# A change to a kernel

A Trainium2 kernel in raw Bass. Each change is traced through the code before it is run; then its result is given, and at the end why.

## The inputs

From the reference program:

~~~python
kernel_name = 'mk_pixart_resid_d4_seqx_r8_c10e00'
~~~

The reference program's inputs, by name, type and shape:

~~~text
x: float32 [64, 64, 128]
ctx_1024: float32 [64, 64, 128]
condB_tau: float32 [64]
fside_BxS2_0: float32 [64, 64]
condB_pt: float32 [64]
_lenS2: int32 [64]
L0_xcond_Wq: float32 [128, 128]
L0_xcond_bq: float32 [128]
L0_xcond_Wk: float32 [128, 128]
L0_xcond_bk: float32 [128]
L0_xcond_Wv: float32 [128, 128]
L0_xcond_bv: float32 [128]
L0_xcond_Wo: float32 [128, 128]
L0_xcond_bo: float32 [128]
L0_ffn_g_info: float32 [12, 2, 128]
L0_ffn_W_qkv: float32 [128, 384]
L0_ffn_W_proj: float32 [128, 128]
L0_ffn_b_proj: float32 [128]
L1_xcond_Wq: float32 [128, 128]
L1_xcond_bq: float32 [128]
L1_xcond_Wk: float32 [128, 128]
L1_xcond_bk: float32 [128]
L1_xcond_Wv: float32 [128, 128]
L1_xcond_bv: float32 [128]
L1_xcond_Wo: float32 [128, 128]
L1_xcond_bo: float32 [128]
L1_ffn_Wg: float32 [128, 8]
L1_ffn_We: float32 [128, 128]
L1_ffn_be: float32 [128]
L2_xcond_W_a: float32 [128, 128]
L2_xcond_W_c: float32 [128, 256]
L2_ffn_gate_w: float32 [128, 8]
L2_ffn_sh_gate: float32 [128, 256]
L2_ffn_sh_up: float32 [128, 256]
L2_ffn_sh_down: float32 [256, 128]
L2_ffn_rt_gate: float32 [8, 128, 256]
L2_ffn_rt_up: float32 [8, 128, 256]
L2_ffn_rt_down: float32 [8, 256, 128]
L3_xcond_Wq: float32 [128, 128]
L3_xcond_bq: float32 [128]
L3_xcond_Wk: float32 [128, 128]
L3_xcond_bk: float32 [128]
L3_xcond_Wv: float32 [128, 128]
L3_xcond_bv: float32 [128]
L3_xcond_Wo: float32 [128, 128]
L3_xcond_bo: float32 [128]
L3_ffn_Wr: float32 [8, 128]
L3_ffn_br: float32 [8]
L3_ffn_W1: float32 [8, 512, 128]
L3_ffn_b1: float32 [8, 512]
L3_ffn_W2: float32 [8, 128, 512]
L3_ffn_b2: float32 [8, 128]
~~~

## The kernel

This version passes the check below. Parts that the changes do not touch are left out, as marked.

~~~python
from contextlib import ExitStack
import numpy as np
import concourse.bass as bass
from concourse import mybir
from concourse.alu_op_type import AluOpType as ALU
ACT = mybir.ActivationFunctionType
AX = mybir.AxisListType
F32 = mybir.dt.float32
BF16 = mybir.dt.bfloat16
I32 = mybir.dt.int32
U32 = mybir.dt.uint32
B, S, D = 64, 64, 128
H, E = 16, 8
G = H // 2
TOK = B * S
TILES = TOK // 128
CHUNK = 512
CHUNKS = TOK // CHUNK
TPC = CHUNK // 128
# ... lines 20 to 22 left out
NE = 8
# ... lines 24 to 26 left out
SLOTS = -(-(TOK // 128 + 8 - 1) // 4) * 4
TWO_ONES = float(np.array([0x3F803F80], np.uint32).view(np.float32)[0])
UNIT = 4
UNITS = B // UNIT
# ... lines 31 to 37 stand in the diff
for _n, _w in CST:
    CST_AT[_n] = CST_COLS
    CST_COLS += _w
def constants():
# ... lines 42 to 45 left out
    parts = {
# ... lines 47 to 49 left out
        "head4": head[:, None] % HPR == np.arange(HPR)[None, :],
# ... lines 51 to 59 stand in the diff
        "slot_no": np.arange(SLOTS)[None, :] + 0 * p[:, None],
        "row_no": 128 * (SLOTS + np.arange(TILES))[None, :] + p[:, None],
        "spare_row": 128 * np.arange(SLOTS)[None, :] + p[:, None],
    }
    return np.concatenate([parts[n] for n, _ in CST], axis=1).astype(np.float32)
def wait_reuse(eng, semaphore, value):
    if not isinstance(value, int) or value > 0:
        eng.wait_ge(semaphore, value)
def pipeline(eng, count, period, lag, step):
    first = -(-max(lag + 1, period) // period)
    for k in range(first * period):
        step(k, k // period, k % period, lambda l, k=k: k - l >= 0)
    with eng.Fori(first, count // period) as turn:
        for u in range(period):
            step(turn * period + u, turn, u, lambda l: True)
    for k in range(count, count + lag):
        step(k, k // period, k % period, lambda l, k=k: k - l < count)
def unrolled(count, lag, step):
    for k in range(count + lag):
        step(k, k // 2, k % 2, lambda l, k=k: 0 <= k - l < count)
def build(nc, a, out):
    ctx = ExitStack()
    with ctx:
        def sb(name, shape, dt=F32):
            return ctx.enter_context(nc.sbuf_tensor(name, shape, dt))
        def pb(name, banks):
            return ctx.enter_context(nc.psum_tensor(name, [128, 512 * banks], F32))
        def sem(name):
# ... lines 88 to 95 stand in the diff
        xd = [xd_all[:, i] for i in range(2)]
        cst = sb("cst", [128, CST_COLS])
        def const(name, rows=128):
            return cst[0:rows, CST_AT[name]:CST_AT[name] + dict(CST)[name]]
        ident = const("ident")
# ... lines 101 to 103 left out
        heads_rep = const("heads_rep")
        mean_h = const("mean_h")
# ... lines 106 to 111 stand in the diff
        slot_no = const("slot_no")
        row_no = const("row_no")
        spare_row = const("spare_row")
# ... lines 115 to 119 left out
        REG_ROWS = HPR * REG
# ... lines 121 to 125 left out
        stats = sb("stats", [128, TILES, 6])
# ... lines 127 to 133 stand in the diff
        tau_s = sb("tau_s", [128, B])
# ... lines 135 to 143 left out
        rt = sb("rt", [128, 4, NE, TILES])
# ... lines 145 to 150 left out
        logit = sb("logit", [128, NE, TILES])
        oh = sb("oh", [128, NE, TILES])
        o_rows, ots = [x[:, :, :].rearrange("p e t -> p (e t)") for x in (logit, oh)]
        mx = [sb(f"mx{i}", [128, G]) for i in range(2)]
        kbd = [P_t[:, CHUNK * i:CHUNK * i + CHUNK] for i in range(2)]
# ... lines 156 to 162 stand in the diff
        n2 = [kbd[0], kbd[1], Pt[0], Pt[1], Pr[0]]
        sq = [P_t[:, CHUNK * c:CHUNK * c + CHUNK] for c in range(4)] + [work[1][:, CHUNK * c:CHUNK * c + CHUNK] for c in range(4)]
        simr = th[0][0:CHUNKS, :]
        gate = sb("gate", [128, 4, TILES])
        guide_pad = gate[:, :, :].rearrange("p j t -> p (j t)")[:, 0:3 * H]
        ones128 = sb("ones128", [128, 128])
# ... lines 169 to 184 left out
        rw = sb("rw", [128, 2, NE])
        rb = sb("rb", [128, NE])
        dest = sb("dest", [128, TILES], U32)
        ei = sb("ei", [128, 2, NE], I32)
        ef = sb("ef", [128, 3, NE])
# ... lines 190 to 199 stand in the diff
        hb, hT, act2 = kbd, Pt, sc2
        b1r = maskR[0:3, :]
# ... lines 202 to 208 stand in the diff
        psT = pb("psT", 1)
        psY = pb("psY", 1)
        psS = [ps_sc[:, 512 * i:512 * i + 512] for i in range(2)]
        psP = [ps_sc[:, 1024 + 512 * i:1536 + 512 * i] for i in range(2)]
        psO = [ps_pt[:, 512 * i:512 * i + 512] for i in range(2)]
# ... lines 214 to 222 left out
        ROUTE_STEPS = 9
# ... lines 224 to 229 left out
        xn_ready = sem("xn_ready")
        xn_half = sem("xn_half")
        xt_in_psum = sem("xt_in_psum")
        xt_ready = sem("xt_ready")
# ... lines 234 to 245 left out
        scores_ready = sem("scores_ready")
# ... lines 247 to 259 left out
        slot_free = sem("slot_free")
        stored = sem("stored")
        w1f_loaded = sem("w1f_loaded")
        route_pe = sem("route_pe")
        logit_half = sem("logit_half")
        logit_ready = sem("logit_ready")
        y_kept = sem("y_kept")
        route_step = sem("route_step")
        route_act = sem("route_act")
        rank_ready = sem("rank_ready")
# ... lines 270 to 292 left out
        th_ready = sem("th_ready")
# ... lines 294 to 301 stand in the diff
        tiles_loaded = [sem(f"tiles_loaded{i}") for i in range(2)]
        rows_out = [sem(f"rows_out{i}") for i in range(2)]
        rows_back = [sem(f"rows_back{i}") for i in range(4)]
# ... lines 305 to 312 stand in the diff
        sh_hid = sem("sh_hid")
        sh_out = sem("sh_out")
        sh_added = sem("sh_added")
        e_turned = sem("e_turned")
        e_xT = sem("e_xT")
        e_hidden = sem("e_hidden")
        e_act = sem("e_act")
        e_h = sem("e_h")
# ... lines 321 to 325 left out
        b_rows = sem("b_rows")
# ... lines 327 to 332 stand in the diff
        sim_pe = sem("sim_pe")
# ... lines 334 to 355 left out
        units_before = [UNITS * l for l in range(5)]
        DELTA_ROWS, CLASS_ROWS = RG * 6, RG * 5
        SHARED_LN = [2, 3, 5, 6, 7]
        MOE = [(5, 256, SLOTS, 0), (7, 512, SLOTS, SLOTS)]
        def rows_of(dram, tile, n=1):
# ... lines 361 to 365 left out
        def _(sp):
# ... lines 367 to 388 left out
            for h in range(2):
                sp.dma_start(gcols[64 * h:64 * h + 64, 0, :], a["pt2"][h:h + 1, :].broadcast_to([64, TILES])).then_inc(l2_loaded, 16)
# ... lines 391 to 400 stand in the diff
                for h in range(2):
                    for j in range(3):
                        at = 32 * r + 3 * h + j
                        sp.dma_start(delta_r[at:at + 1, :].rearrange("o (p k) -> o p k", k=S),
                                     dlb[32 * h:32 * h + 32, j, :]).then_inc(rows_moved, 16)
# ... lines 406 to 411 stand in the diff
                for h in range(3):
                    src = clsb[:, h // 2, :].rearrange("c (p h k) -> c p h k", h=2, k=S)[:, :, h % 2, :]
                    sp.dma_start(class_r[32 * r + h:32 * r + h + 1, :].rearrange("o (c p k) -> o c p k", c=CHUNKS, k=S),
                                 src).then_inc(class_moved, 16)
# ... lines 416 to 421 stand in the diff
                sp.dma_start(maskR[j:j + 1, :].rearrange("o (t j k) -> o t j k", j=2, k=S)[:, :, j, :],
                             wmaskb_by_tile[j]).then_inc(win_rows, 16)
            sp.wait_ge(scores_ready, units_before[3])
            sp.dma_start(QT[:, 0:TOK].rearrange("p (t d) -> p t d", d=D),
                         a["ctx_1024"].rearrange("b s d -> (b s) d").rearrange("(t p) d -> p t d", p=128)).then_inc(ctx2_loaded, 16)
            def mixture(m):
# ... lines 428 to 441 left out
                else:
# ... lines 443 to 448 left out
                    for h in range(2):
# ... lines 450 to 452 left out
# ... lines 453 to 464 stand in the diff
                for q in range(4):
                    sp.dma_start(QT[:, 0:TOK].rearrange("p (t d) -> p t d", d=D)[:, 8 * q:8 * q + 8, :],
# ... lines 467 to 470 left out
            for q in range(4):
                sp.wait_ge(x_updated, TILES * 7 + 8 * q + 8)
                sp.dma_start(ov[:, 8 * q:8 * q + 8, :], X[:, 8 * q:8 * q + 8, :]).then_inc(stored, 16)
            sp.wait_ge(stored, 64)
        @block.gpsimd
# ... lines 476 to 482 stand in the diff
# ... lines 483 to 551 left out
            def keep_xt(k, turn, u, live):
# ... lines 553 to 555 left out
                pool.tensor_copy(xt2[u], xts[u][:, :]).then_inc(x2_copied, 1)
            pipeline(pool, CHUNKS, 2, 0, keep_xt)
            def mixture(m):
# ... lines 559 to 585 stand in the diff
                    pool.wait_ge(e_y, before + k + 1)
                    pool.sem_inc(slot_free, 1)
# ... lines 588 to 603 left out
        def _(v):
# ... lines 605 to 647 left out
            def norms(l):
# ... lines 649 to 671 left out
                v.tensor_tensor(rstd[:, :], t, y, ALU.mult).then_inc(norm_ready, 1)
# ... lines 673 to 684 stand in the diff
                                    rstd[:, bass.ds(t, 1)], nmr[:, bass.ds(t, 1)], ALU.mult, ALU.add).then_inc(xn_half, 1)
# ... lines 686 to 691 left out
                def step(k, turn, u, live):
                    if live(0):
                        take_values(l, k, u)
                    if l == 0 and live(4):
                        for t in range(TPC):
                            tile_stats(0, (k - 4) * TPC + t)
# ... lines 698 to 841 left out
                def step(k, turn, u, live):
                    if live(0):
                        v.wait_ge(xt_in_psum, CHUNKS + k + 1)
                        v.tensor_copy(KT[:, bass.ds(k * CHUNK, CHUNK)], (psT, psY)[u][:, :]).then_inc(xt_ready, 1)
                    if live(1):
                        r = (u + 1) % 2
                        v.wait_ge(q_proj, CHUNKS + k)
                        v.tensor_scalar(QT[:, bass.ds((k - 1) * CHUNK, CHUNK)], psS[r][:, :], bqkv[:, 1, 0:1],
                                        float(E) ** -0.5, ALU.add, ALU.mult).then_inc(q_ready, 1)
# ... lines 851 to 870 left out
# ... lines 871 to 900 stand in the diff
                v.tensor_tensor_scan(flat(1), not_first, flat(2), 0.0, ALU.mult, ALU.add).then_inc(route_step, 1)
                v.wait_ge(route_step, n + 7)
                v.tensor_tensor(flat(3), flat(1), flat(2), ALU.subtract).then_inc(route_step, 1)
                v.wait_ge(route_step, n + 8)
                v.tensor_tensor(flat(3), flat(3), psO[1][:, 0:256], ALU.add).then_inc(route_step, 1)
                v.wait_ge(route_step, n + 9)
            def mixture1():
                norms(3)
                def step(k, turn, u, live):
# ... lines 910 to 913 left out
                    if live(2):
                        r = u
                        v.wait_ge(route_pe, k - 1)
                        for h, ps in enumerate((psS[r], psO[r])):
# ... lines 918 to 920 left out
                            v.tensor_tensor(Yt[:, bass.ds((k - 2) * CHUNK + 256 * h, 256)].rearrange("p (t d) -> p t d", d=D),
                                            two[:, :, NE:], be[:, :].unsqueeze(1).broadcast_to([128, 2, D]),
# ... lines 923 to 929 stand in the diff
                v.wait_ge(route_act, 1)
                v.tensor_reduce(gate[:, 2, :], rt[:, 2, :, :].rearrange("p e t -> p t e"), AX.X, ALU.add).then_inc(keep_step, 1)
# ... lines 932 to 979 left out
            def mixture(m):
# ... lines 981 to 1035 stand in the diff
                        for j in range(2):
# ... lines 1037 to 1046 left out
                def expert_step(k, turn, u, live):
                    s = u % 2
# ... lines 1049 to 1055 stand in the diff
                        wait_reuse(v, e_hidden, before + k - 1)
                        v.tensor_copy(xT[s], (psT, psY)[s][:, 0:128]).then_inc(e_xT, 1)
                    if live(1):
                        r = (s + 1) % 2
# ... lines 1060 to 1066 stand in the diff
                        v.tensor_copy(hT[s][:, 0:F], psP[s][:, 0:F]).then_inc(e_hT, 1)
                pipeline(v, tiles, 8, 2, expert_step)
# ... lines 1069 to 1089 left out
        def _(act):
# ... lines 1091 to 1096 left out
            def normalise(ln, k, u):
                wait_reuse(act, xt_in_psum, CHUNKS * ln + k - 1)
                tiles = TPC // 2 if ln in SHARED_LN else TPC
                for j in range(tiles):
                    t = k * TPC + j
                    act.activation(xn[u][:, j, :], X[:, bass.ds(t, 1), :].rearrange("p o d -> p (o d)"),
                                   ACT.Identity, bias=nmr[:, bass.ds(t, 1)],
                                   scale=rstd[:, bass.ds(t, 1)]).then_inc(xn_ready, TPC // tiles)
# ... lines 1105 to 1113 left out
                def step(k, turn, u, live):
                    take_keys(l, k, u)
                    take_upper_values(l, k, u)
# ... lines 1117 to 1159 left out
                def step(k, turn, u, live):
                    s, r = u, (u + 1) % 2
                    if live(1):
                        act.wait_ge(reg_turned, k)
                        wait_reuse(act, reg_pv, k - 2)
                        act.activation(Pt[r][:, 0:4 * RG * REG_ROWS].rearrange("p (g q) -> p g q", q=REG_ROWS),
                                       psP[r].rearrange("p (g q) -> p g q", q=32)[:, :, 0:REG_ROWS], ACT.Copy).then_inc(reg_evac, 1)
                    if live(0):
                        act.wait_ge(reg_shifted, k + 1)
                        wait_reuse(act, reg_turned, k - 1)
                        act.activation(reg_p[s].rearrange("p (b j s) -> p b j s", b=4, j=2),
                                       reg_s[s].rearrange("p (b s) -> p b s", b=4).unsqueeze(2).broadcast_to([128, 4, 2, S]),
                                       ACT.Exp).then_inc(reg_exp, 1)
# ... lines 1173 to 1192 left out
                def step(k, turn, u, live):
                    normalise(3, k, u)
# ... lines 1195 to 1231 left out
            def mixture(m):
# ... lines 1233 to 1244 stand in the diff
                            wait_reuse(act, sh_hid, 2 * k + j - 1)
                            act.activation(sc2[j][:, :], psS[j][:, :], ACT.Silu).then_inc(sh_act, 1)
                    pipeline(act, CHUNKS, 2, 0, shared_step)
                def expert_step(k, turn, u, live):
                    s = u % 2
                    if live(1):
                        r = (s + 1) % 2
# ... lines 1252 to 1258 stand in the diff
                    if live(3):
                        act.wait_ge(e_out, before + k - 2)
# ... lines 1261 to 1276 left out
        def _(pe):
            pe.wait_ge(w0_loaded, 32)
            def normalised(ln, k):
                pe.wait_ge(xn_ready, TPC * (CHUNKS * ln + k + 1))
                if ln in SHARED_LN:
                    pe.wait_ge(xn_half, TPC // 2 * (CHUNKS * SHARED_LN.index(ln) + k + 1))
# ... lines 1283 to 1294 left out
                def step(k, turn, u, live):
                    if l == 0:
                        pe.wait_ge(ctx_first if k < 2 else ctx_loaded, 16 if k < 2 else 48)
                    project_kv(l, k, ctxT[:, k * CHUNK:k * CHUNK + CHUNK], u)
# ... lines 1299 to 1412 left out
            def turn_x(ln, k, u):
                normalised(ln, k)
                wait_reuse(pe, xt_ready, CHUNKS * ln + k - 1)
# ... lines 1416 to 1423 stand in the diff
            def mixture1():
                pe.wait_ge(w1f_loaded, 48)
                def step(k, turn, u, live):
                    if live(0):
                        turn_x(3, k, u)
                    if live(1):
                        r = (u + 1) % 2
                        pe.wait_ge(xt_ready, CHUNKS * 3 + k)
                        wait_reuse(pe, y_kept, 2 * (k - 2))
                        for j in range(TPC):
                            mm = pe.matmul((psS[r], psO[r])[j // 2][:, (NE + D) * (j % 2):(NE + D) * (j % 2 + 1)],
# ... lines 1435 to 1441 stand in the diff
# ... lines 1442 to 1486 left out
                pipeline(pe, CHUNKS, 2, 3, step)
# ... lines 1488 to 1506 stand in the diff
                        for j in range(2):
                            for half, ps, made, free, n in ((0, psS, sh_gate, sh_act, 2 * k + j - 1), (1, psP, sh_up, sh_hid, 2 * k + j - 1)):
                                wait_reuse(pe, free, n)
                                at = NE * 512 + 256 * half + 128 * j
                                pe.matmul(ps[j][:, :], wv[:, at:at + 128], KT[:, bass.ds(k * CHUNK, CHUNK)],
# ... lines 1512 to 1517 stand in the diff
                            for j in range(2):
                                at = (NE + 1) * 512 + NE * 256 + 128 * j
                                mm = pe.matmul(psO[r][:, 128 * t:128 * t + 128], sh_h[r][j][:, 128 * t:128 * t + 128],
# ... lines 1521 to 1528 stand in the diff
# ... lines 1529 to 1533 left out
                def expert_step(k, turn, u, live):
# ... lines 1535 to 1543 stand in the diff
                        e_in = expert_in((u + 3) % 4)
                        pe.wait_ge(e_xT, before + k)
# ... lines 1546 to 1712 left out
~~~

## The check

Each version is built for the chip and then run in the instruction-level simulator with its race detector on. The run must end, and the outputs must be finite and agree with the reference within bounds. A version can fail by a data race, a semaphore race, a deadlock, NaN or inf, wrong values, a read of memory that it has not written, or a refusal by the build. The simulator fills memory that was never written with NaN and refuses most reads of bytes that still belong to an earlier tile.

## Change 1, to the kernel above

~~~diff
--- before.py
+++ after.py
@@ -31,7 +31,8 @@
 RG = 4
 HPR = H // RG
 CST = [("ident", 128), ("v_mask", 16), ("add_left", 128), ("head4", HPR), ("heads_pad", 48),
-       ("heads_rep", 128), ("mean_h", 8), ("first_w", 256), ("not_first", 256), ("upto", 128), ("idx_row", 64),
+       ("heads_rep", 128), ("mean_h", 8), ("first_w", NE), ("not_first", 256), ("upto", 128), ("below", 128),
+       ("not_first8", 64), ("region", 64), ("idx_row", 64),
        ("idx_col", 1), ("half_f", 128), ("slot_no", SLOTS), ("row_no", TILES), ("spare_row", SLOTS)]
 CST_AT = {}
 CST_COLS = 0
@@ -51,9 +52,12 @@
         "heads_pad": np.concatenate([np.zeros((128, 16)), head[:, None] == np.arange(H)[None, :], np.zeros((128, 16))], axis=1),
         "heads_rep": head[:, None] == p[None, :] % H,
         "mean_h": (p[:, None] // H == np.arange(CHUNKS)[None, :]) * (-0.5 / H),
-        "first_w": np.repeat(NE - np.arange(NE), TILES)[None, :] + 0 * p[:, None],
+        "first_w": NE - np.arange(NE)[None, :] + 0 * p[:, None],
         "not_first": np.tile(np.arange(TILES) > 0, NE)[None, :] + 0 * p[:, None],
         "upto": p[:, None] <= p[None, :],
+        "below": -1.0 * (p[:, None] > p[None, :]),
+        "not_first8": np.tile(np.arange(8) > 0, NE)[None, :] + 0 * p[:, None],
+        "region": (p[:, None] == 0) * (np.repeat(np.arange(NE) * TOK, 8)[None, :] - 1.0),
         "idx_row": np.arange(S)[None, :] + 0 * p[:, None],
         "idx_col": p[:, None] % S,
         "half_f": p[None, :] // S == p[:, None],
@@ -88,8 +92,9 @@
             return ctx.enter_context(nc.semaphore(name))
         X = sb("X", [128, TILES, D])
         ctxT = sb("ctxT", [128, TOK])
-        QT = sb("QT", [128, TILES * (D + 1)])
-        rows_of_x = QT[:, :].rearrange("p (t d) -> p t d", d=D + 1)
+        QT = sb("QT", [128, TILES * (D + 2)])
+        ROW = [D + 2, D + 1]
+        rows_of_x = [QT[:, 0:TILES * w].rearrange("p (t d) -> p t d", d=w) for w in ROW]
         KT = sb("KT", [128, TOK])
         VB = sb("VB", [128, B, G, 2, E + 1])
         xd_all = sb("xd", [128, 2, BPC, 2, S])
@@ -106,6 +111,9 @@
         first_w = const("first_w")
         not_first = const("not_first")
         upto = const("upto")
+        below = const("below")
+        not_first8 = const("not_first8")
+        region = const("region")
         idx_row = const("idx_row")
         idx_col = const("idx_col")
         half_f = const("half_f", 2)
@@ -127,7 +135,7 @@
         lnw = sb("lnw", [128, 6, TILES])
         rstd = sb("rstd", [128, TILES])
         nmr = sb("nmr", [128, TILES])
-        work = [sb("work0", [128, 4 * CHUNK]), sb("work1", [128, 2 * CHUNK + 2 * TPC * (D + 1)])]
+        work = [sb("work0", [128, 4 * CHUNK]), sb("work1", [128, 2 * CHUNK + 2 * TPC * (D + 2)])]
         xn = [work[0][:, CHUNK * i:CHUNK * i + CHUNK].rearrange("p (t d) -> p t d", d=D) for i in range(2)]
         xts = [work[0][:, CHUNK * (2 + i):CHUNK * (3 + i)] for i in range(2)]
         tau_b = sb("tau_b", [128, B])
@@ -156,7 +164,7 @@
         Pt = [P_t[:, CHUNK * (2 + i):CHUNK * (3 + i)] for i in range(2)]
         Pr = [keys_by_head[0][:, 2 * i:2 * i + 2].rearrange("p b h s -> p (b h s)") for i in range(2)]
         sc2 = [work[1][:, CHUNK * i:CHUNK * i + CHUNK] for i in range(2)]
-        xl = [work[1][:, 2 * CHUNK + TPC * (D + 1) * i:2 * CHUNK + TPC * (D + 1) * (i + 1)] for i in range(2)]
+        xl = [work[1][:, 2 * CHUNK + TPC * (D + 2) * i:2 * CHUNK + TPC * (D + 2) * (i + 1)] for i in range(2)]
         th = [xl[i][:, 0:CHUNK] for i in range(2)]
         reg_s = [work[0][:, 4 * S * i:4 * S * i + 4 * S] for i in range(2)]
         reg_p = [th[i] for i in range(2)]
@@ -190,10 +198,12 @@
         slots = sb("slots", [128, SLOTS, NE])
         slotf = sb("slotf", [128, SLOTS])
         slot_e = sb("slot_e", [128, SLOTS], I32)
+        slot_row = sb("slot_row", [128, SLOTS], I32)
+        skip = sb("skip", [128, NE])
         wv = VB[:, :, :, :, :].rearrange("p b g i d -> p (b g i d)")
         v_groups = VB[:, :, :, :, :].rearrange("p b g i d -> p (b g) i d")
         ys = xts
-        by_row = lambda x: x[:, :].rearrange("p (t d) -> p t d", d=D + 1)
+        by_row = lambda x, m: x[:, 0:TPC * ROW[m]].rearrange("p (t d) -> p t d", d=ROW[m])
         to_row = [sb(f"to_row{i}", [128, TPC], U32) for i in range(2)]
         xT = [Pr[i][:, 0:128] for i in range(2)]
         sh_h = [kbd, Pt]
@@ -202,7 +212,8 @@
         b2r = sb("b2r", [3, NE * D], BF16)
         b2l = sb("b2l", [64, 3, 16])
         b2b = sb("b2b", [64, 3, 16], BF16)
-        xs_dram = [nc.dram_tensor(f"xs_dram{m}", [SLOTS * 128, D + 1], F32).ap() for m in range(2)]
+        XS_ROWS = NE * TOK + (SLOTS - TILES) * 128
+        xs_dram = [nc.dram_tensor(f"xs_dram{m}", [XS_ROWS, ROW[m]], F32).ap() for m in range(2)]
         ys_dram = nc.dram_tensor("ys_dram", [SLOTS * 128 + TOK, D], F32).ap()
         ps_sc = pb("ps_sc", RG)
         ps_pt = pb("ps_pt", 2)
@@ -294,8 +305,12 @@
         mw_loaded = sem("mw_loaded")
         zero_ready = sem("zero_ready")
         zeroed = sem("zeroed")
-        xn_kept = sem("xn_kept")
         place_step = sem("place_step")
+        group_step = sem("group_step")
+        group_scan = sem("group_scan")
+        group_rank = sem("group_rank")
+        placed = sem("placed")
+        counted = sem("counted")
         score_act = sem("score_act")
         scattered = sem("scattered")
         experts_loaded = sem("experts_loaded")
@@ -305,8 +320,6 @@
         numbered = sem("numbered")
         row_nos = sem("row_nos")
         scored = sem("scored")
-        rows_scaled = sem("rows_scaled")
-        xT_kept = sem("xT_kept")
         sh_gate = sem("sh_gate")
         sh_up = sem("sh_up")
         sh_act = sem("sh_act")
@@ -327,6 +340,9 @@
         b_loaded = sem("b_loaded")
         ones_again = sem("ones_again")
         PLACE_STEPS = [0, 12, 24]
+        GROUPS = CHUNKS // 2
+        GROUP_STEPS = 7
+        by_group = lambda x: x[:, :, :].rearrange("p e t -> p (e t)").rearrange("p (q e t) -> p q e t", q=GROUPS, e=NE)
         gauss_ready = sem("gauss_ready")
         g_loaded = sem("g_loaded")
         sim_step = sem("sim_step")
@@ -391,10 +407,12 @@
             sp.dma_start(rw[:, 0, :], a["L2_ffn_gate_w"]).then_inc(mw_loaded, 16)
             sp.dma_start(rw[:, 1, :], a["L3_ffn_WrT"]).then_inc(mw_loaded, 16)
             sp.dma_start(rb[:, :], a["L3_ffn_br"].broadcast_to([128, NE])).then_inc(mw_loaded, 16)
-            sp.wait_ge(zero_ready, 1)
-            for m in range(2):
-                sp.dma_start(xs_dram[m].rearrange("(t p) d -> p t d", p=128),
-                             xl[0][:, 0:D + 1].unsqueeze(1).broadcast_to([128, SLOTS, D + 1])).then_inc(zeroed, 16)
+            def zero_rows(m):
+                sp.wait_ge(zero_ready, 1)
+                zeros = slots[:, :, :].rearrange("p s e -> p (s e)")[:, 0:2 * ROW[m]]
+                n = XS_ROWS // 256
+                sp.dma_start(xs_dram[m].rearrange("(t p r) d -> p t (r d)", p=128, r=2),
+                             zeros.unsqueeze(1).broadcast_to([128, n, 2 * ROW[m]])).then_inc(zeroed, 16)
             wmaskb_by_tile = [wmaskb[32 * j:32 * j + 32, :] for j in range(2)]
             sp.wait_ge(delta_split, 5)
             for r in range(RG):
@@ -406,6 +424,7 @@
             sp.wait_ge(rows_moved, 16 * DELTA_ROWS)
             sp.dma_start(dl[:, 1, :], a["L3_ffn_b1"]).then_inc(b_loaded, 16)
             sp.dma_start(b2l[:, 1, :], a["L3_ffn_b2"]).then_inc(b_loaded, 16)
+            zero_rows(0)
             sp.wait_ge(sim_step, 12)
             sp.wait_ge(sim_pool, 6)
             for r in range(RG):
@@ -416,6 +435,7 @@
                 for h in range(2):
                     sp.dma_start(class_l[32 * r + h:32 * r + h + 1, :].rearrange("o (c k) -> o c k", c=CHUNKS),
                                  clsb[:, 3 + h, :]).then_inc(class_moved, 16)
+            zero_rows(1)
             sp.wait_ge(win_step, 7)
             sp.wait_ge(win_filled, 1)
             for j in range(2):
@@ -453,12 +473,15 @@
                         sp.dma_start(wv[:, 4096 + 2048 * h:6144 + 2048 * h].rearrange("p (e j d) -> p e j d", e=4, j=4),
                                      a["L3_ffn_W2T"][e].rearrange("e (j p) d -> p e j d", p=128)).then_inc(experts_loaded, 16)
                 sp.wait_ge(scattered, 16 * TILES * (m + 1))
-                def groups(dram, k):
-                    return dram[bass.ds(k * 512, 512), :].rearrange("(t p) d -> p t d", p=128)
-                def step(k, turn, u, live):
-                    wait_reuse(sp, e_xT, (before + 4 * k - 4) if not isinstance(k, int) or k > 1 else 0)
-                    sp.dma_start(by_row(xl[u]), groups(xs_dram[m], k)).then_inc(tiles_loaded[u], 16)
-                pipeline(sp, tiles // 4, 2, 0, step)
+                sp.wait_ge(place_step, PLACE_STEPS[m + 1])
+                rows = [sp.alloc_register(f"row{m}{i}") for i in range(4)]
+                for k in range(tiles):
+                    g, j = k // 4, k % 4
+                    if j == 0 and g >= 2:
+                        sp.wait_ge(e_h, before + 4 * g - 4)
+                    sp.reg_load(rows[j], slot_row[0:1, k:k + 1])
+                    at = sp.snap(rows[j], min_val=0, max_val=XS_ROWS - 128)
+                    sp.dma_start(by_row(xl[g % 2], m)[:, j, :], xs_dram[m][bass.ds(at, 128), :]).then_inc(tiles_loaded[g % 2], 16)
                 for i in range(2):
                     sp.wait_ge(rows_out[i], 16 * (tiles // 2) * (m + 1))
                 ys_rows = ys_dram[SLOTS * 128:, :].rearrange("(t p) d -> p t d", p=128)
@@ -476,7 +499,7 @@
         def _(pool):
             pool.memset(onesr[:, :], 1.0).then_inc(consts_ready, 1)
             pool.memset(ones128[:, :], 1.0).then_inc(consts_ready, 1)
-            pool.memset(xl[0][:, 0:D + 1], 0.0).then_inc(zero_ready, 1)
+            pool.memset(slots[:, :, :], 0.0).then_inc(zero_ready, 1)
             pool.wait_ge(cst_loaded, CST_DMAS * 16)
             pool.tensor_copy(half[:, :], half_f).then_inc(half_ready, 1)
             pool.tensor_copy(add_l[:, :], const("add_left")).then_inc(consts_ready, 1)
@@ -559,27 +582,18 @@
                 ln, F, tiles, before = MOE[m]
                 if m == 0:
                     pool.wait_ge(cx_in_psum, CHUNKS)
-                def step(k, turn, u, live):
-                    pool.wait_ge(xn_ready, TPC * (CHUNKS * ln + k + 1))
-                    pool.wait_ge(xn_half, TPC // 2 * (CHUNKS * SHARED_LN.index(ln) + k + 1))
-                    pool.sem_inc(slot_free, 1)
-                    pool.tensor_copy(QT[:, bass.ds(k * TPC * (D + 1), TPC * (D + 1))].rearrange("p (t d) -> p t d", d=D + 1)[:, :, 0:D],
-                                     xn[u][:, :, :]).then_inc(xn_kept, 1)
-                pipeline(pool, CHUNKS, 2, 0, step)
-                pool.tensor_copy(rows_of_x[:, :, D], row_no).then_inc(numbered, 1)
+                else:
+                    pool.wait_ge(scores_ready, units_before[4])
+                pool.tensor_copy(rows_of_x[m][:, :, D], row_no).then_inc(numbered, 1)
                 pool.wait_ge(numbered, m + 1)
-                pool.wait_ge(xn_kept, CHUNKS * (m + 1))
                 pool.wait_ge(zeroed, 32)
-                if m == 0:
-                    pool.wait_ge(scored, 2)
-                    rows = rows_of_x[:, :, 0:D]
-                    pool.tensor_tensor(rows, rows, gate[:, 3, :].unsqueeze(2).broadcast_to([128, TILES, D]),
-                                       ALU.mult).then_inc(rows_scaled, 1)
-                    pool.wait_ge(rows_scaled, 1)
-                pool.wait_ge(place_step, PLACE_STEPS[m + 1])
-                for t in range(TILES):
-                    pool.indirect_dma_start(xs_dram[m][:, :], bass.IndirectOffsetOnAxis(dest[:, t:t + 1], 0),
-                                            rows_of_x[:, t, :], None).then_inc(scattered, 16)
+                for q in range(GROUPS):
+                    pool.wait_ge(placed, GROUPS * m + q + 1)
+                    if m == 0:
+                        pool.wait_ge(scored, 2 * q + 2)
+                    for t in range(8 * q, 8 * q + 8):
+                        pool.indirect_dma_start(xs_dram[m][:, :], bass.IndirectOffsetOnAxis(dest[:, t:t + 1], 0),
+                                                rows_of_x[m][:, t, :], None).then_inc(scattered, 16)
                 def put_back(k, turn, u, live):
                     if u % 4 == 0:
                         pool.wait_ge(row_nos, before // 4 + 2 * turn + u // 4 + 1)
@@ -673,12 +687,10 @@
                 v.wait_ge(norm_ready, 2 * l + 1)
                 v.scalar_tensor_tensor(nmr[:, :], lnw[:, 0, :], -0.5, rstd[:, :], ALU.mult, ALU.mult).then_inc(norm_ready, 1)
                 n_ln = n + 9
-            def normalise_half(ln, k, u, m=None):
+            def normalise_half(ln, k, u):
                 if ln not in SHARED_LN:
                     return
                 wait_reuse(v, xt_in_psum, CHUNKS * ln + k - 1)
-                if m is not None:
-                    wait_reuse(v, xn_kept, CHUNKS * m + k - 1)
                 for j in range(TPC // 2, TPC):
                     t = k * TPC + j
                     v.tensor_scalar(xn[u][:, j, :], X[:, bass.ds(t, 1), :].rearrange("p o d -> p (o d)"),
@@ -871,30 +883,22 @@
             def xt_evac(ln, k, u):
                 v.wait_ge(xt_in_psum, CHUNKS * ln + k + 1)
                 v.tensor_copy(xts[u][:, :], (psT, psY)[u][:, :]).then_inc(xt_ready, 1)
-            def routing(r):
-                n = ROUTE_STEPS * r
+            def routing():
+                n = 0
                 by_tile = lambda x: x.rearrange("p e t -> p t e")
                 best = lambda j: gate[:, j, :].unsqueeze(1).broadcast_to([128, NE, TILES])
-                if r == 0:
-                    v.wait_ge(logit_half, 2 * CHUNKS)
-                else:
-                    v.wait_ge(logit_ready, CHUNKS * r)
+                v.wait_ge(logit_half, 2 * CHUNKS)
                 v.tensor_reduce(gate[:, 0, :], by_tile(logit[:, :, :]), AX.X, ALU.max).then_inc(route_step, 1)
                 v.wait_ge(route_step, n + 1)
                 v.tensor_tensor(rt[:, 0, :, :], logit[:, :, :], best(0), ALU.subtract).then_inc(route_step, 1)
                 v.wait_ge(route_step, n + 2)
-                v.scalar_tensor_tensor(rt[:, 1, :, :], rt[:, 0, :, :], 0.0, first_w.rearrange("p (e t) -> p e t", e=NE),
+                v.scalar_tensor_tensor(rt[:, 1, :, :], rt[:, 0, :, :], 0.0, first_w.unsqueeze(2).broadcast_to([128, NE, TILES]),
                                        ALU.is_equal, ALU.mult).then_inc(route_step, 1)
                 v.wait_ge(route_step, n + 3)
                 v.tensor_reduce(gate[:, 1, :], by_tile(rt[:, 1, :, :]), AX.X, ALU.max).then_inc(route_step, 1)
                 v.wait_ge(route_step, n + 4)
                 v.tensor_tensor(oh[:, :, :], rt[:, 1, :, :], best(1), ALU.is_equal).then_inc(route_step, 1)
-                if r == 1:
-                    v.wait_ge(score_act, 1)
-                    v.tensor_scalar(gate[:, 3, :], gate[:, 2, :], 1.0, None, ALU.add).then_inc(scored, 1)
-                    v.wait_ge(scored, 1)
-                    v.reciprocal(gate[:, 3, :], gate[:, 3, :]).then_inc(scored, 1)
-                v.wait_ge(rank_ready, 2 * r + 2)
+                v.wait_ge(rank_ready, 2)
                 v.tensor_copy(rt[:, 2, :, :], psO[0][:, 0:256].rearrange("p (e t) -> p e t", e=NE)).then_inc(route_step, 1)
                 v.wait_ge(route_step, n + 6)
                 flat = lambda j: rt[:, j, :, :].rearrange("p e t -> p (e t)")
@@ -923,7 +927,7 @@
                                             ALU.add).then_inc(y_kept, 1)
                 v.wait_ge(norm_ready, 2 * 3 + 2)
                 pipeline(v, CHUNKS, 2, 2, step)
-                routing(0)
+                routing()
                 v.scalar_tensor_tensor(rt[:, 1, :, :], rt[:, 3, :, :], float(CAP), oh[:, :, :], ALU.is_le, ALU.mult).then_inc(keep_step, 1)
                 v.wait_ge(keep_step, 1)
                 v.tensor_reduce(gate[:, 1, :], rt[:, 1, :, :].rearrange("p e t -> p t e"), AX.X, ALU.add).then_inc(keep_step, 1)
@@ -981,55 +985,93 @@
                 ln, F, tiles, before = MOE[m]
                 norms(ln)
                 v.wait_ge(mw_loaded, 48)
-                def step(k, turn, u, live):
-                    if live(0):
-                        normalise_half(ln, k, u, m)
-                    if live(1):
-                        if m == 0:
-                            wait_reuse(v, xT_kept, k - 2)
-                        xt_evac(ln, k - 1, (u + 1) % 2)
+                v.wait_ge(zeroed, 32)
+                lg, one, scan, at = by_group(logit), by_group(oh), by_group(rt[:, 2]), by_group(rt[:, 3])
+                eq, diff = by_group(rt[:, 1]), by_group(rt[:, 0])
+                def best_of(q):
+                    n = GROUP_STEPS * (GROUPS * m + q)
+                    ts = slice(8 * q, 8 * q + 8)
+                    by_tile = lambda x: x[:, q].rearrange("p e t -> p t e")
+                    over = lambda j: gate[:, j, ts].unsqueeze(1).broadcast_to([128, NE, 8])
+                    v.wait_ge(logit_ready, CHUNKS * m + 2 * q + 2)
+                    v.tensor_reduce(gate[:, 0, ts], by_tile(lg), AX.X, ALU.max).then_inc(group_step, 1)
+                    v.wait_ge(group_step, n + 1)
+                    v.tensor_tensor(diff[:, q], lg[:, q], over(0), ALU.subtract).then_inc(group_step, 1)
+                    v.wait_ge(group_step, n + 2)
+                    v.scalar_tensor_tensor(eq[:, q], diff[:, q], 0.0, first_w.unsqueeze(2).broadcast_to([128, NE, 8]),
+                                           ALU.is_equal, ALU.mult).then_inc(group_step, 1)
+                    v.wait_ge(group_step, n + 3)
+                    v.tensor_reduce(gate[:, 1, ts], by_tile(eq), AX.X, ALU.max).then_inc(group_step, 1)
+                    v.wait_ge(group_step, n + 4)
+                    v.tensor_tensor(one[:, q], eq[:, q], over(1), ALU.is_equal).then_inc(group_step, 1)
+                    v.wait_ge(group_step, n + 5)
+                    flat = lambda x: x[:, q].rearrange("p e t -> p (e t)")
+                    v.tensor_tensor_scan(flat(scan), not_first8, flat(one), 0.0, ALU.mult, ALU.add).then_inc(group_scan, 1)
+                def place(q):
+                    n = GROUP_STEPS * (GROUPS * m + q)
+                    ts = slice(8 * q, 8 * q + 8)
+                    if m == 0:
+                        v.wait_ge(score_act, q + 1)
+                        v.tensor_scalar(gate[:, 3, ts], gate[:, 2, ts], 1.0, None, ALU.add).then_inc(scored, 1)
+                    v.wait_ge(group_rank, GROUPS * m + q + 1)
+                    v.tensor_tensor(at[:, q], psO[q % 2][:, 64:128].rearrange("p (e t) -> p e t", e=NE), one[:, q],
+                                    ALU.mult).then_inc(group_step, 1)
+                    if m == 0:
+                        v.wait_ge(scored, 2 * q + 1)
+                        v.reciprocal(rows_of_x[0][:, ts, D + 1], gate[:, 3, ts]).then_inc(scored, 1)
+                    v.wait_ge(group_step, n + 6)
+                    v.tensor_reduce(gate[:, 1, ts], at[:, q].rearrange("p e t -> p t e"), AX.X, ALU.add).then_inc(group_step, 1)
+                    v.wait_ge(group_step, n + 7)
+                    v.tensor_copy(dest[:, ts], gate[:, 1, ts]).then_inc(placed, 1)
+                def step(k, turn, u, live):
+                    if live(0):
+                        for j in range(TPC // 2, TPC):
+                            t = k * TPC + j
+                            v.tensor_scalar(rows_of_x[m][:, t, 0:D], X[:, t, :], rstd[:, t:t + 1], nmr[:, t:t + 1],
+                                            ALU.mult, ALU.add).then_inc(xn_half, 1)
                     if live(2):
-                        r = u
-                        if m == 0:
-                            v.wait_ge(xt_ready, CHUNKS * ln + k - 1)
-                            v.tensor_copy(KT[:, bass.ds((k - 2) * CHUNK, CHUNK)], xts[r][:, :]).then_inc(xT_kept, 1)
-                        v.wait_ge(route_pe, CHUNKS * (m + 1) + k - 1)
-                        src = psO[r][:, 0:NE * TPC].rearrange("p (t e) -> p e t", e=NE)
-                        dst = logit[:, :, bass.ds((k - 2) * TPC, TPC)]
+                        c = k - 2
+                        v.wait_ge(route_pe, CHUNKS * (m + 1) + c + 1)
+                        src = psO[c % 2][:, 0:NE * TPC].rearrange("p (t e) -> p e t", e=NE)
+                        dst = lg[:, c // 2, :, TPC * (c % 2):TPC * (c % 2) + TPC]
                         if m == 0:
                             v.tensor_copy(dst, src).then_inc(logit_ready, 1)
                         else:
                             v.tensor_tensor(dst, src, rb[:, :].unsqueeze(2).broadcast_to([128, NE, TPC]), ALU.add).then_inc(logit_ready, 1)
+                        if c % 2 == 1:
+                            best_of(c // 2)
+                    if k >= 4 and k % 2 == 0:
+                        place(k // 2 - 2)
                 v.wait_ge(norm_ready, 2 * ln + 2)
-                pipeline(v, CHUNKS, 2, 2, step)
-                routing(m + 1)
+                unrolled(CHUNKS, 3, step)
                 n = PLACE_STEPS[m]
                 def done(ins):
                     nonlocal n
                     ins.then_inc(place_step, 1)
                     n += 1
-                done(v.tensor_scalar(ei[:, 0, :], rt[:, 1, :, TILES - 1], 127.0, None, ALU.add))
+                v.wait_ge(counted, m + 1)
+                done(v.tensor_scalar(ei[:, 0, :], psO[0][:, 256:256 + NE], 127.0, None, ALU.add))
                 v.wait_ge(place_step, n)
                 done(v.tensor_scalar(ei[:, 1, :], ei[:, 0, :], 7, None, ALU.arith_shift_right))
                 v.wait_ge(place_step, n)
                 done(v.tensor_copy(ef[:, 0, :], ei[:, 1, :]))
                 v.wait_ge(place_step, n)
                 done(v.tensor_tensor_scan(ef[:, 1, :], ones128[:, 0:NE], ef[:, 0, :], 0.0, ALU.mult, ALU.add))
+                done(v.tensor_scalar(skip[:, :], ef[:, 0, :], -128.0, float(TOK), ALU.mult, ALU.add))
                 v.wait_ge(place_step, n)
                 done(v.tensor_tensor(slots[:, :, :], slot_no.unsqueeze(2).broadcast_to([128, SLOTS, NE]),
                                      ef[:, 1, :].unsqueeze(1).broadcast_to([128, SLOTS, NE]), ALU.is_ge))
-                done(v.tensor_tensor(ef[:, 2, :], ef[:, 1, :], ef[:, 0, :], ALU.subtract))
                 v.wait_ge(place_step, n)
                 done(v.tensor_reduce(slotf[:, :], slots[:, :, :], AX.X, ALU.add))
-                done(v.scalar_tensor_tensor(rt[:, 0, :, :], ef[:, 2, :].unsqueeze(2).broadcast_to([128, NE, TILES]), 128.0,
-                                            rt[:, 3, :, :], ALU.mult, ALU.add))
                 v.wait_ge(place_step, n)
                 done(v.tensor_scalar(slot_e[:, :], slotf[:, :], float(NE - 1), None, ALU.min))
-                done(v.scalar_tensor_tensor(rt[:, 1, :, :], rt[:, 0, :, :], -1.0, oh[:, :, :], ALU.add, ALU.mult))
+                done(v.tensor_tensor(slots[:, :, :], slots[:, :, :], skip[:, :].unsqueeze(1).broadcast_to([128, SLOTS, NE]), ALU.mult))
                 v.wait_ge(place_step, n)
-                done(v.tensor_reduce(gate[:, 2, :], rt[:, 1, :, :].rearrange("p e t -> p t e"), AX.X, ALU.add))
+                done(v.tensor_reduce(slotf[:, :], slots[:, :, :], AX.X, ALU.add))
                 v.wait_ge(place_step, n)
-                done(v.tensor_copy(dest[:, :], gate[:, 2, :]))
+                done(v.scalar_tensor_tensor(slotf[:, :], slot_no, 128.0, slotf[:, :], ALU.mult, ALU.add))
+                v.wait_ge(place_step, n)
+                done(v.tensor_copy(slot_row[:, :], slotf[:, :]))
                 assert n == PLACE_STEPS[m + 1], n
                 def shared_step(k, turn, u, live):
                     if live(0):
@@ -1049,7 +1091,7 @@
                     if u % 4 == 3 and live(0):
                         v.wait_ge(e_turned, before + k + 1)
                         wait_reuse(v, rows_out[u // 4], 64 * (tiles // 8) * m + 64 * turn)
-                        v.tensor_tensor(to_row[u // 4][:, :], by_row(xl[u // 4])[:, :, D], spare_row[:, bass.ds(k - 3, TPC)],
+                        v.tensor_tensor(to_row[u // 4][:, :], by_row(xl[u // 4], m)[:, :, D], spare_row[:, bass.ds(k - 3, TPC)],
                                         ALU.max).then_inc(row_nos, 1)
                     if live(0):
                         v.wait_ge(e_turned, before + k + 1)
@@ -1060,7 +1102,9 @@
                         if m == 0:
                             v.wait_ge(e_act, before + k)
                             wait_reuse(v, e_hturned, before + k - 2)
-                            v.tensor_tensor(hb[r][:, 0:F], act2[r][:, 0:F], psS[r][:, F:2 * F], ALU.mult).then_inc(e_h, 1)
+                            score = by_row(xl[(u + 7) % 8 // 4], m)[:, (u + 3) % 4, D + 1:D + 2]
+                            v.scalar_tensor_tensor(hb[r][:, 0:F], psS[r][:, F:2 * F], score, act2[r][:, 0:F],
+                                                   ALU.mult, ALU.mult).then_inc(e_h, 1)
                     if live(2):
                         v.wait_ge(e_hturned, before + k - 1)
                         wait_reuse(v, e_out, before + k - 3)
@@ -1233,12 +1277,20 @@
                 ln, F, tiles, before = MOE[m]
                 rstds(ln)
                 def step(k, turn, u, live):
-                    wait_reuse(act, xn_kept, CHUNKS * m + k - 1)
-                    normalise(ln, k, u)
-                pipeline(act, CHUNKS, 2, 0, step)
+                    if live(0):
+                        for t in range(k * TPC, k * TPC + TPC // 2):
+                            act.activation(rows_of_x[m][:, t, 0:D], X[:, t, :], ACT.Identity, bias=nmr[:, t:t + 1],
+                                           scale=rstd[:, t:t + 1]).then_inc(xn_ready, 2)
+                    if live(1):
+                        c = k - 1
+                        act.wait_ge(xt_in_psum, CHUNKS * ln + c + 1)
+                        act.activation(KT[:, CHUNK * c:CHUNK * c + CHUNK], (psT, psY)[c % 2][:, :], ACT.Copy).then_inc(xt_ready, 1)
+                    if m == 0 and k >= 3 and k % 2 == 1:
+                        q = (k - 3) // 2
+                        act.wait_ge(group_step, GROUP_STEPS * q + 1)
+                        act.activation(gate[:, 2, 8 * q:8 * q + 8], gate[:, 0, 8 * q:8 * q + 8], ACT.Exp, scale=-1.0).then_inc(score_act, 1)
+                unrolled(CHUNKS, 2, step)
                 if m == 0:
-                    act.wait_ge(route_step, ROUTE_STEPS + 1)
-                    act.activation(gate[:, 2, :], gate[:, 0, :], ACT.Exp, scale=-1.0).then_inc(score_act, 1)
                     def shared_step(k, turn, u, live):
                         for j in range(2):
                             act.wait_ge(sh_gate, 2 * k + j + 1)
@@ -1252,7 +1304,8 @@
                         act.wait_ge(e_hidden, before + k)
                         if m == 0:
                             wait_reuse(act, e_h, before + k - 2)
-                            act.activation(act2[r][:, 0:F], psS[r][:, 0:F], ACT.Silu).then_inc(e_act, 1)
+                            score = by_row(xl[(u + 7) % 8 // 4], m)[:, (u + 3) % 4, D + 1:D + 2]
+                            act.activation(act2[r][:, 0:F], psS[r][:, 0:F], ACT.Silu, scale=score).then_inc(e_act, 1)
                         else:
                             wait_reuse(act, e_hturned, before + k - 2)
                             act.activation(hb[r][:, 0:F], psS[r][:, 0:F], ACT.Relu).then_inc(e_h, 1)
@@ -1416,8 +1469,8 @@
                 for j in range(TPC):
                     mm = pe.transpose((psT, psY)[u][:, 128 * j:128 * j + 128], xn[u][:, j, :], ident)
                 mm.then_inc(xt_in_psum, 1)
-            def ranks(r):
-                pe.wait_ge(route_step, ROUTE_STEPS * r + 5)
+            def ranks():
+                pe.wait_ge(route_step, 5)
                 cols = oh[:, :, :].rearrange("p e t -> p (e t)")
                 pe.matmul(psO[0][:, 0:256], ones128[:, :], cols, start=True, stop=True).then_inc(rank_ready, 1)
                 pe.matmul(psO[1][:, 0:256], upto, cols, start=True, stop=True).then_inc(rank_ready, 1)
@@ -1435,7 +1488,7 @@
                                            xts[r][:, 128 * j:128 * j + 128], w1f[:, :], start=True, stop=True)
                         mm.then_inc(route_pe, 1)
                 pipeline(pe, CHUNKS, 2, 1, step)
-                ranks(0)
+                ranks()
             def attention2():
                 pe.wait_ge(l2_loaded, 80)
                 pe.wait_ge(win_rows, 32)
@@ -1488,19 +1541,41 @@
             def mixture(m):
                 ln, F, tiles, before = MOE[m]
                 pe.wait_ge(mw_loaded, 48)
-                def step(k, turn, u, live):
-                    if live(0):
-                        turn_x(ln, k, u)
+                one, scan = by_group(oh), by_group(rt[:, 2])
+                flat = lambda x, q: x[:, q].rearrange("p e t -> p (e t)")
+                so_far = lambda q: scan[:, q, :, 7:8]
+                def rank(q):
+                    pe.wait_ge(group_scan, GROUPS * m + q + 1)
+                    wait_reuse(pe, placed, GROUPS * m + q - 1)
+                    at = psO[q % 2][:, 64:128]
+                    pe.matmul(at, below, flat(one, q), start=True, stop=False)
+                    pe.matmul(at, ones128[:, :], flat(scan, q), start=False, stop=False)
+                    for p in range(q):
+                        pe.matmul(at.rearrange("p (e t) -> p e t", e=NE), ones128[:, :], so_far(p).broadcast_to([128, NE, 8]),
+                                  start=False, stop=False)
+                    pe.matmul(at, ones128[:, :], region, start=False, stop=True).then_inc(group_rank, 1)
+                def step(k, turn, u, live):
+                    if live(0):
+                        normalised(ln, k)
+                        wait_reuse(pe, xt_ready, CHUNKS * ln + k - 1)
+                        for j in range(TPC):
+                            mm = pe.transpose((psT, psY)[k % 2][:, 128 * j:128 * j + 128], rows_of_x[m][:, TPC * k + j, 0:D], ident)
+                        mm.then_inc(xt_in_psum, 1)
+                    if k >= 4 and k % 2 == 0:
+                        rank(k // 2 - 2)
                     if live(1):
-                        r = (u + 1) % 2
-                        pe.wait_ge(xt_ready, CHUNKS * ln + k)
-                        wait_reuse(pe, logit_ready, CHUNKS * m + k - 2)
+                        c = k - 1
+                        pe.wait_ge(xt_ready, CHUNKS * ln + c + 1)
+                        wait_reuse(pe, logit_ready, CHUNKS * m + c - 1)
                         for j in range(TPC):
-                            mm = pe.matmul(psO[r][:, NE * j:NE * j + NE], xts[r][:, 128 * j:128 * j + 128], rw[:, m, :],
-                                           start=True, stop=True)
+                            mm = pe.matmul(psO[c % 2][:, NE * j:NE * j + NE], KT[:, CHUNK * c + 128 * j:CHUNK * c + 128 * j + 128],
+                                           rw[:, m, :], start=True, stop=True)
                         mm.then_inc(route_pe, 1)
-                pipeline(pe, CHUNKS, 2, 1, step)
-                ranks(m + 1)
+                unrolled(CHUNKS, 3, step)
+                for q in range(GROUPS):
+                    mm = pe.matmul(psO[0][:, 256:256 + NE], ones128[:, :], so_far(q).rearrange("p e t -> p (e t)"),
+                                   start=(q == 0), stop=(q == GROUPS - 1))
+                mm.then_inc(counted, 1)
                 pe.wait_ge(experts_loaded, 16 * (6 if m == 0 else 10))
                 def shared_step(k, turn, u, live):
                     if live(0):
@@ -1512,6 +1587,8 @@
                                           start=True, stop=True).then_inc(made, 1)
                     if live(1):
                         r = (u + 1) % 2
+                        if isinstance(k, int) and k <= 2:
+                            pe.wait_ge(place_step, PLACE_STEPS[1])
                         pe.wait_ge(sh_hid, 2 * k)
                         wait_reuse(pe, sh_added, k - 2)
                         for t in range(TPC):
@@ -1521,8 +1598,6 @@
                                                wv[:, at:at + 128], start=(j == 0), stop=(j == 1))
                         mm.then_inc(sh_out, 1)
                 if m == 0:
-                    pe.wait_ge(xT_kept, CHUNKS)
-                    pe.wait_ge(route_step, ROUTE_STEPS * 2)
                     pipeline(pe, CHUNKS, 2, 1, shared_step)
                     pe.wait_ge(sh_added, CHUNKS)
                 pe.wait_ge(place_step, PLACE_STEPS[m + 1])
@@ -1535,9 +1610,9 @@
                     s = u % 2
                     if live(0):
                         if u % 4 == 0:
-                            pe.wait_ge(tiles_loaded[u // 4], 16 * (tiles // 8) * m + 16 * (turn + 1))
+                            pe.wait_ge(tiles_loaded[u // 4], 64 * (tiles // 8) * m + 64 * (turn + 1))
                         wait_reuse(pe, e_xT, before + k - 1)
-                        pe.transpose((psT, psY)[s][:, 0:128], by_row(xl[u // 4])[:, u % 4, 0:D], ident).then_inc(e_turned, 1)
+                        pe.transpose((psT, psY)[s][:, 0:128], by_row(xl[u // 4], m)[:, u % 4, 0:D], ident).then_inc(e_turned, 1)
                     if live(1):
                         r = (s + 1) % 2
                         pe.reg_load(experts[(u + 3) % 4], slot_e[0:1, bass.ds(k - 1, 1)])
~~~

### Trace

1. Hunks in order.
- Constants: `first_w` shrinks to NE; `below`, `not_first8`, `region` are added.
- `QT` grows to `TILES * (D + 2)`; rows are 130 wide for m=0 and 129 for m=1; `work1` and `xl` widen.
- `slot_row` and `skip` are new; `xs_dram` gets `XS_ROWS` rows.
- Semaphores: `xn_kept`, `rows_scaled`, `xT_kept` go; `group_step`, `group_scan`, `group_rank`, `placed`, `counted` come.
- SP: zeroing from `slots`, and tile loads through `slot_row` registers.
- Pool: no row copies; scatter per group of 8 tiles.
- DVE: grouped routing (`best_of`, `place`), then slot arithmetic; score folded into the expert product.
- ACT: writes `rows_of_x`, evacuates transposes into `KT`, per-group Exp, scaled Silu.
- PE: `rank(q)` in `psO[q % 2][:, 64:128]`, logits in `psO[c % 2][:, 0:32]`, counts in `psO[0][:, 256:264]`.

2. Sizes. TOK = 4096, CHUNKS = 8, TILES = 32, GROUPS = 4, SLOTS = ceil(39/4)*4 = 40. XS_ROWS = 32768 + 1024 = 33792, and 33792/256 = 132 exactly. The zero source takes 2*130 = 260 of the 320 columns of `slots`, which fits. SBUF growth is 32 columns in `QT`, 8 in `work1`, and a few hundred constant and slot columns less the 248 saved in `first_w`; it is small.

3. Does zeroing race with the later use of `slots`? Pool memsets before `zero_ready`; SP waits for it; DVE waits `v.wait_ge(zeroed, 32)` before writing `slots`, and both DMAs are needed to make 32. That closes it.

4. Are ranks right? `below[p, m]` is -1 for p > m, so the first matmul subtracts later rows in the same tile; `ones128` times the inclusive scan adds everything through tile t; earlier groups add `scan[..., 7]`; `region` adds e*4096 - 1 from partition 0 only. The result is the zero-based row. The group is issued contiguously on PE, so no other start flag clears the bank inside it. The values are correct.

5. Do the slot rows agree? Each finished expert contributes `4096 - 128*tiles_e`, so slot k of expert e reads e*4096 + 128*(k - S_e). Slots past the last expert read from 32768 on; at least 32 slots are in use, so the largest is 32768 + 7*128 = 33664 = XS_ROWS - 128. In bounds, and zeroed. The `done` calls number 12: four through the scan, `skip`, `is_ge`, reduce, min, mult, reduce, scalar_tensor_tensor, copy. The assertion holds. The in-place `slots` product waits for count 8, after the reduce that reads it.

6. Are counts consistent? ACT adds 2 for two tiles, giving `xn_ready` 4 per chunk = TPC; DVE adds 2 to `xn_half`. `tiles_loaded` gets four DMAs of 16 per group, and PE waits in units of 64. `scored` gains 2 per group: place(q) waits 2q+1, Pool waits 2q+2. `group_step` gains 5 in `best_of` and 2 in `place`. Question: at k=4 DVE runs place(0) after c=2 but before best_of(1), which is at k=5; so 6 and 7 land before the next n=7. Order holds through place(1) at k=6, before best_of(2) at k=7.

7. Can reloading `xl` overtake readers? SP waits `e_h` for the last tile of the earlier use; `e_h` follows the score reads, and for m=1 follows `e_xT`, which DVE issues after `to_row`. Closed.

8. PSUM banks of the grouped loop. `psO[0]` now carries logits of even chunks and ranks of even groups. First question: can logits c=4 (PE step 5, `psO[0]`) overlap place(0) reading `psO[0][:, 64:128]` at DVE step 4? PE step 5 first does `normalised(ln, k)` for chunk 5, whose `xn_half` increments come from DVE step 5, after `v.wait_ge(group_step, n + 6)` has waited for that read. Closed by this wait.

9. Second question: can rank(0) overlap the evacuation of logits c=2?
- DVE step 3: c=1, then best_of(0), ending in `group_scan` = 1.
- DVE step 4: `xn_half` for chunk 4, then `v.wait_ge(route_pe, CHUNKS * (m + 1) + c + 1)` with c=2, then a read of `psO[0][:, 0:32]` by `v.tensor_copy(dst, src)`.
- PE step 3 wrote logits c=2, so that `route_pe` value is reached before PE step 4.
- PE step 4: `normalised` for chunk 4, the `xt_ready` wait (ACT only), transposes, then `rank(0)`: `pe.wait_ge(group_scan, GROUPS * m + q + 1)` = 1, and `wait_reuse(pe, placed, -1)` is skipped. Then it writes `psO[0][:, 64:128]`.
The DVE increments needed are `group_scan` 1 from step 3 and `xn_half` from the start of step 4; both precede the read of `psO[0]`. Nothing in PE step 4 before the rank waits for `logit_ready` = 3. The logits' own wait, `wait_reuse(pe, logit_ready, CHUNKS * m + c - 1)`, stands after the rank and with c=3 asks only for 2. So a TensorE write and a VectorE read of one bank, all quadrants, are unordered.

10. Does the column split help? The Trainium skill's PSUM page says two engines on the same bank and quadrant collide even at disjoint columns, and that guarding must go by bank and quadrant. The columns 0:32 and 64:128 of `psO[0]` share a 2 KiB bank, so they do not save it.

11. Other trips. rank(1) at k=6 uses `psO[1]` while DVE reads c=4 in `psO[0]`; c=3 was read before `group_scan` 2. No conflict. rank(2) at k=8 needs `group_scan` 3 from DVE step 7, while DVE step 8 reads c=6 in `psO[0]`: the same gap, this time without a transpose wait. rank(3) at k=10 follows c=7. The count matmul follows rank(3), after place(2) has read `psO[0]`. For m=1 the gaps repeat.

12. Weighing. Values, bounds and counts hold, and no wait cycle appears. The fault met first is rank(0) against the c=2 evacuation, with rank(2) against c=6 next. Byte ranges are disjoint, so values would survive a checker that tracks only bytes; one that tracks banks should report it. The forecast is a PSUM bank conflict between PE and DVE on `psO[0]`.

Verdict before the run: it fails with a data race (chance of passing: 29 in 100).

### Result

The version failed with a data race.

~~~text
PsumBankConflict: PSUM bank conflict (core 0): DVE READ(ps_pt) and the earlier PE WRITE(ps_pt) both use PSUM bank 4, partitions 0-31, and nothing orders them: the earlier instruction is PE instruction #5067 and engine DVE is only synchronized with PE instructions through #5060.
Prior Instruction I-14558 :  PE Matmult out=[dt.float32@ps_pt_set+64:[[1024, 128], [1, 64]]] in=[dt.float32@cst_set+1044:[[1413, 128], [1, 64]], dt.float32@ones128_set:[[128, 128], [1, 128]]] start_tensor_calc=False stop_tensor_calc=True tile_size=(128, 128) tile_position=(0, 0)  update:S[group_rank]++1
Current Instruction I-4147 : DVE TensorCopy wait:S[route_pe]>=11 out=[dt.float32@logit_set+64:[[256, 128], [8, 8], [1, 4]]] in=[dt.float32@ps_pt_set:[[1024, 128], [1, 8], [8, 4]]]  update:S[logit_ready]++1
~~~

## Trying a fix

Step 9 found it: `route_pe` >= 11 marks chunk 2, and PE #5067 is `rank(0)`'s `region` matmul. `rank` must await `logit_ready`. Step 8 missed the reverse: logits c=5 enter `psO[1]` after `rank(1)`, unordered with `place(1)`'s read; awaiting `group_step` mends that.

~~~diff
--- before.py
+++ after.py
@@ -1548,4 +1548,5 @@
                     pe.wait_ge(group_scan, GROUPS * m + q + 1)
                     wait_reuse(pe, placed, GROUPS * m + q - 1)
+                    pe.wait_ge(logit_ready, CHUNKS * m + min(2 * q + 3, CHUNKS))
                     at = psO[q % 2][:, 64:128]
                     pe.matmul(at, below, flat(one, q), start=True, stop=False)
@@ -1568,4 +1569,6 @@
                         pe.wait_ge(xt_ready, CHUNKS * ln + c + 1)
                         wait_reuse(pe, logit_ready, CHUNKS * m + c - 1)
+                        if k >= 6 and k % 4 == 2:
+                            pe.wait_ge(group_step, GROUP_STEPS * (GROUPS * m + k // 2 - 2) + 6)
                         for j in range(TPC):
                             mm = pe.matmul(psO[c % 2][:, NE * j:NE * j + NE], KT[:, CHUNK * c + 128 * j:CHUNK * c + 128 * j + 128],
~~~

Ranks 0 and 2 now follow the reads of chunks 2 and 6, whose logits PE already issued one step earlier, so no cycle arises; the cap at 8 suits rank 3. At k=6 the wait for 13 (41 for m=1) is met by `place(1)`, which needs only `rank(1)` and the ACT exponent. The remaining risk is a fault elsewhere, in the new dynamic tile loads or left-out lines, hidden until now. Chance of passing: 77 in 100.

The patched version passed the check.

The run confirms that the patched version passes; it was not run on a chip, and neither wait was tried alone. The two waits order the accesses that share a bank and keep the grouped loop. At `rank(1)` the first is more than needed: it awaits chunk 4, in `psO[0]`, giving up that overlap. One slip: "needs only" omits the chunk 4 copy before `place(1)`, and m=1 has no exponent.

## Why change 1 failed

The rule that decides, from the Trainium skill's PSUM page, is to guard by bank and quadrant, not by columns. Before the change `ranks` waited for a `route_step` value reached only after all logits were evacuated, so no logit copy was pending. The same rule holds in reverse: a TensorE write must also wait for a pending VectorE read of the ranks. On a chip, accesses that overlap raise `PSUM_COLLISION` and give wrong data (not run).

The trace in hindsight. Step 9 decided it, with the exact pair; step 10 gave the rule, and both hold.

Step 5 is false: "waits for count 8". The `slots` product follows a wait for 7; the min op issued before it makes 8. The reduce is count 7, so the conclusion stands.

Step 11 is false where it clears the whole trip of `rank(1)`. "No conflict" holds for the write of `rank(1)` against the logit reads, but not for what follows it. At PE step 6, logits c=5 are written to `psO[1]` right after `rank(1)`, waiting only for `xt_ready` and `logit_ready` 4, while DVE's `place(1)` may read the ranks in that bank. It comes before `rank(2)` against c=6, so "next" in step 12 is false too. Neither later gap was shown by a run; the patched version orders both, the one by its `group_step` wait and the other by its `logit_ready` wait in `rank`.

To carry over. When a per-group result is put in spare columns of a PSUM bank that a pipelined loop still fills and empties, check each TensorE write against every pending VectorE or ScalarE access to the same bank and quadrant, in both directions, whatever the columns.
